# First-layer edge one-hots moved from VectorE to ScalarE in the sort-and-count phase, and the second batch of slot one-hots resized

A Trainium2 kernel in raw Bass, reviewed for correctness before it was run.

## The reference

~~~python
import numpy as np
import jax
import jax.numpy as jnp
def _softmax(x, axis=-1):
    return jax.nn.softmax(x, axis=axis)
def _gelu(x):
    return jax.nn.gelu(x, approximate=True)
def _silu(x):
    return jax.nn.silu(x)
def _sigmoid(x):
    return jax.nn.sigmoid(x)
def _layernorm(x, axis=-1, eps=1e-05):
    m = jnp.mean(x, axis=axis, keepdims=True)
    v = jnp.var(x, axis=axis, keepdims=True)
    return (x - m) / jnp.sqrt(v + eps)
def _scatter_add(tgt, idx, src, axis=0):
    return tgt.at[idx].add(src)
def _segment_sum(src, seg, n):
    return jax.ops.segment_sum(src, seg, n)
kernel_name = 'mk_gnn_resnorm_d4_gnn_r8_a3efae'
def setup_inputs(seed: int=0):
    np.random.seed(seed)
    _w = jnp.asarray
    def _rec_inputs():
        import jax
        import jax.numpy as jnp
        _gk = jax.random.key(seed)
        x = -0.000202 + 1 * jax.random.normal(jax.random.fold_in(_gk, 1), (6250, 128), jnp.float32)
        _s = jax.random.randint(jax.random.fold_in(_gk, 2), (50000,), 0, 6250, jnp.int32)
        _d = jax.random.randint(jax.random.fold_in(_gk, 3), (50000,), 0, 6250, jnp.int32)
        _loop = jnp.arange(6250, dtype=jnp.int32)
        src = jnp.concatenate([_s, _d, _loop])
        dst = jnp.concatenate([_d, _s, _loop])
        _o = jnp.argsort(dst, stable=True)
        src = src[_o]
        dst = dst[_o]
        edge_attr_64 = 0.000167468 + 1.0002 * jax.random.normal(jax.random.fold_in(_gk, 11), (106250, 64), jnp.float32)
        edge_weight = jax.random.uniform(jax.random.fold_in(_gk, 13), (106250,), jnp.float32, 0.0, 0.999998)
        return (x, src, dst, edge_attr_64, edge_weight)
    x, src, dst, edge_attr_64, edge_weight = _rec_inputs()
    def _L0_gnn_setup():
        import jax, jax.numpy as jnp
        import numpy as np
        N_NODES = 6250
        N_EDGES = 80000
        NODE_DIM = 128
        EDGE_DIM = 64
        HIDDEN_DIM = 128
        key = jax.random.key(seed)
        ks = jax.random.split(key, 12)
        x = jax.random.normal(ks[0], (N_NODES, NODE_DIM), dtype=jnp.float32)
        edge_index = jax.random.randint(ks[1], (2, N_EDGES), 0, N_NODES, dtype=jnp.int64)
        edge_attr = jax.random.normal(ks[2], (N_EDGES, EDGE_DIM), dtype=jnp.float32)
        fan1 = NODE_DIM + EDGE_DIM
        W1 = jax.random.normal(ks[3], (HIDDEN_DIM, fan1), dtype=jnp.float32) / np.sqrt(fan1)
        b1 = jnp.zeros((HIDDEN_DIM,), dtype=jnp.float32)
        W2 = jax.random.normal(ks[4], (HIDDEN_DIM, HIDDEN_DIM), dtype=jnp.float32) / np.sqrt(HIDDEN_DIM)
        b2 = jnp.zeros((HIDDEN_DIM,), dtype=jnp.float32)
        Wih = jax.random.normal(ks[5], (3 * NODE_DIM, HIDDEN_DIM), dtype=jnp.float32) / np.sqrt(HIDDEN_DIM)
        bih = jnp.zeros((3 * NODE_DIM,), dtype=jnp.float32)
        Whh = jax.random.normal(ks[6], (3 * NODE_DIM, NODE_DIM), dtype=jnp.float32) / np.sqrt(NODE_DIM)
        bhh = jnp.zeros((3 * NODE_DIM,), dtype=jnp.float32)
        return {'x': x, 'edge_index': edge_index, 'edge_attr': edge_attr, 'W1': W1, 'b1': b1, 'W2': W2, 'b2': b2, 'Wih': Wih, 'bih': bih, 'Whh': Whh, 'bhh': bhh}
    _L0_gnn_all = _L0_gnn_setup()
    _L0_gnn_in = {k: v for k, v in _L0_gnn_all.items() if k in ('W1', 'b1', 'W2', 'b2', 'Wih', 'bih', 'Whh', 'bhh')}
    del _L0_gnn_all
    def _L1_gnn_setup():
        import jax, jax.numpy as jnp
        import numpy as np
        def _augment_edges(edge_index, num_nodes):
            src0, dst0 = (edge_index[0], edge_index[1])
            loop = jnp.arange(num_nodes, dtype=edge_index.dtype)
            src = jnp.concatenate([src0, dst0, loop])
            dst = jnp.concatenate([dst0, src0, loop])
            return (src, dst)
        key = jax.random.key(seed)
        k1, k2, k3 = jax.random.split(key, 3)
        N, E, D_IN, D_OUT = (12500, 125000, 128, 128)
        x = jax.random.normal(k1, (N, D_IN), dtype=jnp.float32)
        edge_index = jax.random.randint(k2, (2, E), 0, N, dtype=jnp.int64)
        W = jax.random.normal(k3, (D_OUT, D_IN), dtype=jnp.float32) * (1.0 / np.sqrt(D_IN))
        bias = jnp.zeros((D_OUT,), dtype=jnp.float32)
        return {'x': x, 'edge_index': edge_index, 'W': W, 'bias': bias, 'num_nodes': N}
    _L1_gnn_all = _L1_gnn_setup()
    _L1_gnn_in = {k: v for k, v in _L1_gnn_all.items() if k in ('W', 'bias')}
    del _L1_gnn_all
    def _L2_gnn_setup():
        import jax, jax.numpy as jnp
        import numpy as np
        N = 6250
        E = 100000
        D_IN = 128
        D_OUT = 128
        key = jax.random.key(seed)
        k1, k2, k3 = jax.random.split(key, 3)
        seq = jax.random.normal(k1, (N, D_IN), dtype=jnp.float32)
        edge_index = jax.random.randint(k2, (2, E), 0, N, dtype=jnp.int32)
        W = jax.random.normal(k3, (D_IN, D_OUT), dtype=jnp.float32) * (1.0 / np.sqrt(D_IN))
        b = jnp.zeros((D_OUT,), dtype=jnp.float32)
        prelu_w = jnp.full((1,), 0.25, dtype=jnp.float32)
        return {'seq': seq, 'edge_index': edge_index, 'W': W, 'b': b, 'prelu_w': prelu_w}
    _L2_gnn_all = _L2_gnn_setup()
    _L2_gnn_in = {k: v for k, v in _L2_gnn_all.items() if k in ('W', 'b', 'prelu_w')}
    del _L2_gnn_all
    def _L3_gnn_setup():
        import jax, jax.numpy as jnp
        import numpy as np
        N_NODES = 6250
        N_EDGES = 100000
        IN_C, HID, OUT_C = (128, 256, 128)
        def _gcn_norm(edge_index, edge_weight, n_nodes):
            loop = jnp.arange(n_nodes, dtype=edge_index.dtype)
            src = jnp.concatenate([edge_index[0], loop])
            dst = jnp.concatenate([edge_index[1], loop])
            w = jnp.concatenate([edge_weight, jnp.ones((n_nodes,), edge_weight.dtype)])
            deg = jax.ops.segment_sum(w, dst, num_segments=n_nodes)
            dinv = jnp.where(deg > 0, deg ** (-0.5), 0.0)
            norm = dinv[src] * w * dinv[dst]
            return (src, dst, norm)
        def _gcn_conv(x, W, b, src, dst, norm, n_nodes):
            m = x @ W
            msg = m[src] * norm[:, None]
            out = jax.ops.segment_sum(msg, dst, num_segments=n_nodes)
            return out + b
        key = jax.random.key(seed)
        ks = jax.random.split(key, 10)
        x = jax.random.normal(ks[0], (N_NODES, IN_C), dtype=jnp.float32)
        edge_index = jax.random.randint(ks[1], (2, N_EDGES), 0, N_NODES, dtype=jnp.int64)
        edge_weight = jax.random.uniform(ks[2], (N_EDGES,), dtype=jnp.float32)
        def glorot(k, fan_in, fan_out):
            lim = (6.0 / (fan_in + fan_out)) ** 0.5
            return jax.random.uniform(k, (fan_in, fan_out), minval=-lim, maxval=lim, dtype=jnp.float32)
        W1 = glorot(ks[3], IN_C, HID)
        b1 = jnp.zeros((HID,), jnp.float32)
        W2 = glorot(ks[4], HID, HID)
        b2 = jnp.zeros((HID,), jnp.float32)
        W3 = glorot(ks[5], HID, OUT_C)
        b3 = jnp.zeros((OUT_C,), jnp.float32)
        return {'x': x, 'edge_index': edge_index, 'edge_weight': edge_weight, 'W1': W1, 'b1': b1, 'W2': W2, 'b2': b2, 'W3': W3, 'b3': b3}
    _L3_gnn_all = _L3_gnn_setup()
    _L3_gnn_in = {k: v for k, v in _L3_gnn_all.items() if k in ('W1', 'b1', 'W2', 'b2', 'W3', 'b3')}
    del _L3_gnn_all
    return {'x': x, 'src': src, 'dst': dst, 'edge_attr_64': edge_attr_64, 'edge_weight': edge_weight, 'L0_gnn_W1': _L0_gnn_in['W1'], 'L0_gnn_b1': _L0_gnn_in['b1'], 'L0_gnn_W2': _L0_gnn_in['W2'], 'L0_gnn_b2': _L0_gnn_in['b2'], 'L0_gnn_Wih': _L0_gnn_in['Wih'], 'L0_gnn_bih': _L0_gnn_in['bih'], 'L0_gnn_Whh': _L0_gnn_in['Whh'], 'L0_gnn_bhh': _L0_gnn_in['bhh'], 'L1_gnn_W': _L1_gnn_in['W'], 'L1_gnn_bias': _L1_gnn_in['bias'], 'L2_gnn_W': _L2_gnn_in['W'], 'L2_gnn_b': _L2_gnn_in['b'], 'L2_gnn_prelu_w': _L2_gnn_in['prelu_w'], 'L3_gnn_W1': _L3_gnn_in['W1'], 'L3_gnn_b1': _L3_gnn_in['b1'], 'L3_gnn_W2': _L3_gnn_in['W2'], 'L3_gnn_b2': _L3_gnn_in['b2'], 'L3_gnn_W3': _L3_gnn_in['W3'], 'L3_gnn_b3': _L3_gnn_in['b3']}
def reference(x, src, dst, edge_attr_64, edge_weight, L0_gnn_W1, L0_gnn_b1, L0_gnn_W2, L0_gnn_b2, L0_gnn_Wih, L0_gnn_bih, L0_gnn_Whh, L0_gnn_bhh, L1_gnn_W, L1_gnn_bias, L2_gnn_W, L2_gnn_b, L2_gnn_prelu_w, L3_gnn_W1, L3_gnn_b1, L3_gnn_W2, L3_gnn_b2, L3_gnn_W3, L3_gnn_b3):
    import jax
    import jax.numpy as jnp
    def _L0_gnn_ref(x, edge_index, edge_attr, W1, b1, W2, b2, Wih, bih, Whh, bhh):
        import jax, jax.numpy as jnp
        import numpy as np
        N_NODES = 6250
        N_EDGES = 80000
        NODE_DIM = 128
        EDGE_DIM = 64
        HIDDEN_DIM = 128
        src, dst = (edge_index[0], edge_index[1])
        msg_in = jnp.concatenate([x[src], edge_attr], axis=-1)
        h = jax.nn.relu(msg_in @ W1.T + b1)
        messages = h @ W2.T + b2
        agg = jax.ops.segment_sum(messages, dst, num_segments=x.shape[0])
        gi = agg @ Wih.T + bih
        gh = x @ Whh.T + bhh
        i_r, i_z, i_n = jnp.split(gi, 3, axis=-1)
        h_r, h_z, h_n = jnp.split(gh, 3, axis=-1)
        r = jax.nn.sigmoid(i_r + h_r)
        z = jax.nn.sigmoid(i_z + h_z)
        n = jnp.tanh(i_n + r * h_n)
        return (1.0 - z) * n + z * x
    def _L1_gnn_ref(x, edge_index, W, bias, num_nodes):
        import jax, jax.numpy as jnp
        import numpy as np
        def _augment_edges(edge_index, num_nodes):
            src0, dst0 = (edge_index[0], edge_index[1])
            loop = jnp.arange(num_nodes, dtype=edge_index.dtype)
            src = jnp.concatenate([src0, dst0, loop])
            dst = jnp.concatenate([dst0, src0, loop])
            return (src, dst)
        src, dst = _augment_edges(edge_index, num_nodes)
        ones = jnp.ones(dst.shape[0], dtype=x.dtype)
        deg = jax.ops.segment_sum(ones, dst, num_segments=num_nodes)
        dis = jnp.where(deg > 0, jax.lax.rsqrt(jnp.maximum(deg, 1.0)), 0.0)
        norm = dis[src] * dis[dst]
        messages = x[src] * norm[:, None]
        agg = jax.ops.segment_sum(messages, dst, num_segments=num_nodes)
        out = agg @ W.T + bias
        return jax.nn.relu(out)
    def _L2_gnn_ref(seq, edge_index, W, b, prelu_w):
        import jax, jax.numpy as jnp
        import numpy as np
        N = 6250
        E = 100000
        D_IN = 128
        D_OUT = 128
        n = seq.shape[0]
        xW = seq @ W
        loop = jnp.arange(n, dtype=edge_index.dtype)
        row = jnp.concatenate([edge_index[0], loop])
        col = jnp.concatenate([edge_index[1], loop])
        deg = jax.ops.segment_sum(jnp.ones_like(col, dtype=xW.dtype), col, num_segments=n)
        dinv = jnp.where(deg > 0, jax.lax.rsqrt(deg), 0.0)
        norm = dinv[row] * dinv[col]
        msg = xW[row] * norm[:, None]
        out = jax.ops.segment_sum(msg, col, num_segments=n)
        out = out + b
        return jnp.where(out > 0, out, prelu_w[0] * out)
    def _L3_gnn_ref(x, edge_index, edge_weight, W1, b1, W2, b2, W3, b3):
        import jax, jax.numpy as jnp
        import numpy as np
        N_NODES = 6250
        N_EDGES = 100000
        IN_C, HID, OUT_C = (128, 256, 128)
        def _gcn_norm(edge_index, edge_weight, n_nodes):
            loop = jnp.arange(n_nodes, dtype=edge_index.dtype)
            src = jnp.concatenate([edge_index[0], loop])
            dst = jnp.concatenate([edge_index[1], loop])
            w = jnp.concatenate([edge_weight, jnp.ones((n_nodes,), edge_weight.dtype)])
            deg = jax.ops.segment_sum(w, dst, num_segments=n_nodes)
            dinv = jnp.where(deg > 0, deg ** (-0.5), 0.0)
            norm = dinv[src] * w * dinv[dst]
            return (src, dst, norm)
        def _gcn_conv(x, W, b, src, dst, norm, n_nodes):
            m = x @ W
            msg = m[src] * norm[:, None]
            out = jax.ops.segment_sum(msg, dst, num_segments=n_nodes)
            return out + b
        n = x.shape[0]
        src, dst, norm = _gcn_norm(edge_index, edge_weight, n)
        h = jax.nn.relu(_gcn_conv(x, W1, b1, src, dst, norm, n))
        h = jax.nn.relu(_gcn_conv(h, W2, b2, src, dst, norm, n))
        return _gcn_conv(h, W3, b3, src, dst, norm, n)
    edge_index = jnp.stack([src, dst])
    x = _layernorm(x + _L0_gnn_ref(x, edge_index, edge_attr_64, L0_gnn_W1, L0_gnn_b1, L0_gnn_W2, L0_gnn_b2, L0_gnn_Wih, L0_gnn_bih, L0_gnn_Whh, L0_gnn_bhh), axis=-1)
    x = _layernorm(x + _L1_gnn_ref(x, edge_index, L1_gnn_W, L1_gnn_bias, 6250), axis=-1)
    x = _layernorm(x + _L2_gnn_ref(x, edge_index, L2_gnn_W, L2_gnn_b, L2_gnn_prelu_w), axis=-1)
    x = _layernorm(x + _L3_gnn_ref(x, edge_index, edge_weight, L3_gnn_W1, L3_gnn_b1, L3_gnn_W2, L3_gnn_b2, L3_gnn_W3, L3_gnn_b3), axis=-1)
    return x
_drawn_inputs = setup_inputs
def setup_inputs(seed=0):
    import zlib
    import numpy as np
    out = dict(_drawn_inputs(seed))
    spreads = {'L0_gnn_b1': (0.0, 0.1),
     'L0_gnn_b2': (0.0, 0.1),
     'L0_gnn_bih': (0.0, 0.521),
     'L0_gnn_bhh': (0.0, 0.708),
     'L1_gnn_bias': (0.0, 0.1),
     'L2_gnn_b': (0.0, 0.1),
     'L3_gnn_b1': (0.0, 0.1),
     'L3_gnn_b2': (0.0, 0.1),
     'L3_gnn_b3': (0.0, 0.1)}
    factors = {'edge_weight': 3.372}
    for name, (base, spread) in spreads.items():
        noise = np.random.default_rng([zlib.crc32(name.encode()), seed]).standard_normal(out[name].shape)
        drawn = base * np.exp(spread * noise) if base else spread * noise
        out[name] = jnp.asarray(drawn.astype(out[name].dtype))
    for name, factor in factors.items():
        out[name] = (out[name] * factor).astype(out[name].dtype)
    return out
~~~

## The kernel before

This version passed the check below.

Parts that the change does not touch are left out, as marked.

~~~python
from contextlib import ExitStack
import concourse.bass as bass
from concourse import mybir
P = 128
N = 6250
E = 106250
FD = 128
ED = 64
HID = 256
NB = (N + P - 1) // P
NP = NB * P
TS = 16
STEPS = -(-E // (P * TS))
T = STEPS * TS
TR = -(-T // P) * P
TH = 4
W = 64
HS = T // TH
RING = 8
PAD_NODE = N
CB = 7
CHUNKS = NB // CB
EPS = 1e-5
VT = 20
NK = (NB + 1) // 2
NV = 5
SUBS = -(-NK // 2)
HALF = 7
SORT_AT = 4
STAGES = 3
GB = 4
GROUPS = -(-NB // GB)
QB = 4
QS = [(j, min(QB, NB - j)) for j in range(0, NB, QB)]
ROOT_AT = (3, 7, 10, len(QS) - 1)
CHK = 7
CHKS = NB // CHK
LOWS = (16, 24)
LAP = 4 * GB * P
PER_GROUP = 17
EARLY_BY, LATE_BY = 1, 18
FAR = 1e6
# ... lines 43 to 47 left out
ALU = mybir.AluOpType
ACT = mybir.ActivationFunctionType
AX = mybir.AxisListType
# ... lines 51 to 66 left out
def taken_gathered(pool, sem, value):
    pool.wait_ge(sem, value)
    pool.dma_reset(range(sem.num, sem.num + 1))
    pool.sem_clear(sem)
def per_row(col, n):
    return col.unsqueeze(2).to_broadcast([col.shape[0], col.shape[1], n])
def twice(col):
# ... lines 74 to 76 left out
def per_row_pairs(pairs, n):
    return pairs.unsqueeze(2).to_broadcast([pairs.shape[0], pairs.shape[1], n // 2, 2])
def per_block(row, k):
    return row.unsqueeze(1).to_broadcast([row.shape[0], k, row.shape[1]])
def reg_loop(eng, n, body):
    with eng.Fori(0, n) as i:
        body(i)
def build(nc, a, out):
    with ExitStack() as ctx:
        def sb(name, shape, dt=F32, c=ctx):
            return c.enter_context(nc.sbuf_tensor(name, shape, dt))
        def ps(name, shape, c):
            return c.enter_context(nc.psum_tensor(name, shape, F32))
        phase_sems = []
        def sem(name):
            phase_sems.append(nc.alloc_semaphore(name=name))
# ... lines 93 to 98 left out
        p_table = nc.dram_tensor("p_table", [NP, FD], F32).ap()
        tables = [nc.dram_tensor(f"x_table{i}", [NP, 3 * FD], BF16).ap() for i in range(2)]
        tables += [nc.dram_tensor("x_table2", [NP, FD], F32).ap()]
        h_table = nc.dram_tensor("h_table", [NP, HID], F32).ap()
        m_table = nc.dram_tensor("m_table", [NP, FD], F32).ap()
        counts_fwd = nc.dram_tensor("counts_fwd", [NB, P, NP], BF16).ap()
        counts_rev = nc.dram_tensor("counts_rev", [NB, P, NP], BF16).ap()
        weights_fwd = nc.dram_tensor("weights_fwd", [NB, P, NP], F32).ap()
        deg_planes = nc.dram_tensor("deg_planes", [3, NP], BF16).ap()
        left_rec = nc.dram_tensor("left_rec", [P, T, 8], F32).ap()
        left_sum = nc.dram_tensor("left_sum", [P, 2, NP], F32).ap()
# ... lines 110 to 160 left out
        with ExitStack() as c:
# ... lines 162 to 171 left out
            with ExitStack() as c0:
# ... lines 173 to 216 left out
                XQ = 4
                SPLIT_BEFORE = (5, 9)
                xt_in = [sem(f"xt_in{q}") for q in range(XQ)]
                PG = [(j, min(4, NB - j)) for j in range(0, NB, 4)]
                x_cut = [min(NB, 4 * -(-len(PG) * q // XQ)) * P for q in range(XQ + 1)]
                p_cut = [0, 4, 7, 10, len(PG)]
                with nc.Block() as block:
# ... lines 224 to 287 left out
                    def _(dve):
                        chain = Chain(dve, a_dve)
                        V = nc.vector
                        V.memset(ones[:], 1.0).then_inc(ones_done, 1)
                        V.memset(zero[:], 0.0).then_inc(ones_done, 1)
                        dve.wait_ge(iotas, 2)
                        V.tensor_copy(iota_row[:], iota_i[:, 0:P]).then_inc(row_ready, 1)
                        dve.wait_ge(row_ready, 1)
                        chain.step(V.tensor_copy(row_f[:], row_i[:]))
# ... lines 297 to 360 left out
                        chain.step(V.scalar_tensor_tensor(out=tmp_f[:], in0=tmp_f[:], scalar=float(LATE_BY), in1=src_f[:],
                                                          op0=ALU.is_lt, op1=ALU.mult))
                        chain.step(V.tensor_scalar(in_low[:], local0[:], float(W), None, ALU.is_lt))
                        chain.step(V.tensor_tensor(tmp_f[:], tmp_f[:], in_low[:], ALU.mult))
                        chain.step(V.tensor_copy(near_low[:], tmp_f[:]))
# ... lines 366 to 369 left out
                        for q, up_to in enumerate(LOWS):
# ... lines 371 to 375 left out
                            chain.step(V.scalar_tensor_tensor(out=low_local[q][:], in0=in_low[:, 0:n], scalar=FAR,
                                                              in1=local0[:, 0:n], op0=ALU.mult, op1=ALU.add))
                            if q == 1:
                                chain.step(V.tensor_scalar(low_first[q][:], first_i[:, 0:low_steps[q]], LAP - 1, None,
# ... lines 380 to 389 left out
                    def _(pe):
                        pe.wait_ge(ones_done, 2)
                        pe.wait_ge(diags_done, 2)
                        for q in range(2):
                            for b in range(TR // P):
                                mm = nc.tensor.matmul(ps_rep[:, q, b * P:(b + 1) * P], ones[:], diag[:, q, b, :],
                                                      start=True, stop=True)
                        mm.then_inc(rep_done, 1)
# ... lines 398 to 412 left out
                        pe.wait_ge(begin_ready, 1)
                        nc.tensor.matmul(ps_begin, ones[0:NB, :], begin_d[:], start=True,
                                         stop=True).then_inc(begin_done, 1)
            x_room = x[:].rearrange("p b f -> p (b f)")
            rec = rows_a[:, 0:T * 8].rearrange("p (t q) -> p t q", q=8)
            xt_early = [rows_a[:, 5 * 3 * CB * FD // 2 + h * CB * P:5 * 3 * CB * FD // 2 + (h + 1) * CB * P] for h in range(2)]
            key = sb("key", [P, VT], F32, c)
            rank = sb("rank", [P, VT], F32, c)
            rank_s = sb("rank_s", [P, VT], F32, c)
            rank_b = sb("rank_b", [P, VT], BF16, c)
            in_pair = sb("in_pair", [P, VT, NK + 1], BF16, c)
            picked = sb("picked", [P, VT, NK], F32, c)
            at_rank = sb("at_rank", [P, P, VT], BF16, c)
            spread = sb("spread", [P, VT, NV, NK + 1], BF16, c)
            vals_2 = sb("vals_2", [P, VT, NV, 2], BF16, c)
            pair_sum = sb("pair_sum", [P, VT // 4 - 1, 2, NK + 1], BF16, c)
            group_sum = sb("group_sum", [P, VT // 4 - 1, NK + 1], BF16, c)
            slots = sb("slots", [P, 2, NV + 1, NK + 1, 2], BF16, c)
            hot_s = sb("hot_s", [P, 2, 2 * HALF, 2 * P], BF16, c)
            arena = rows_a[:].bitcast(BF16)
            hot_d = arena[:, 0:4 * P * HALF].rearrange("p (h k c) -> p h k c", h=2, c=P)
            hot_w = arena[:, 4 * P * HALF:16 * P * HALF].rearrange("p (h v k c) -> p h v k c", h=2, v=3, c=P)
            ring = x_room[:, 0:RING * TH * FD].rearrange("p (q e) -> p q e", q=RING)
            msg = x_room[:, RING * TH * FD:(RING + 4) * TH * FD].rearrange("p (q e) -> p q e", q=4)
            edge = rows_a[0:ED + 1, 8 * P * HALF:8 * P * HALF + 4 * TH * P].rearrange("p (h e) -> p h e", h=2)
            hot = sb("hot", [P, 4, TH, W], F32, c)
            st_cnt = sb("st_cnt", [P, STAGES, 2, 4 * P], BF16, c)
            st_wt = sb("st_wt", [P, STAGES, 4 * P], F32, c)
            deg_in = sb("deg_in", [P, NB, 4], F32, c)
            deg_out = sb("deg_out", [P, NB], F32, c)
            self_c = sb("self_c", [P, NB], F32, c)
            self_w = sb("self_w", [P, NB], F32, c)
            deg = sb("deg", [P, 4, NB], F32, c)
            ps_sort = ps("ps_sort", [P, 512], c)
            ps_deg = ps("ps_deg", [P, 512], c)
            ps_mat = ps("ps_mat", [P, 3, 512], c)
            pm = ps("pm", [P, 2, TH * FD], c)
            pa = ps("pa", [P, 512], c)
            b_dve, pair_ready, ranked, lots_ready = sem("b_dve"), sem("pair_ready"), sem("ranked"), sem("lots_ready")
            sorted_, sort_read, slots_ready = sem("sorted"), sem("sort_read"), sem("slots_ready")
            hot_d_ready = sem("hot_d_ready")
            groups_ready = sem("groups_ready")
            hots_ready, filled, evicted = sem("hots_ready"), sem("filled"), sem("evicted")
            gathered = [sem(f"gathered{q}") for q in range(RING)]
            edge_in = [sem(f"edge_in{h}") for h in range(2)]
            edge_mul, pre_done, msg_done, passed = sem("edge_mul"), sem("pre_done"), sem("msg_done"), sem("passed")
            hot_ready, step_sum, added = sem("hot_ready"), sem("step_sum"), sem("added")
            staged_out = [sem(f"staged_out{q}") for q in range(STAGES)]
            rec_copied, rec_moved, nodes_in, xt_ahead = sem("rec_copied"), sem("rec_moved"), sem("nodes_in"), sem("xt_ahead")
            count_ready, counted = sem("count_ready"), sem("counted")
            UN = NB * SUBS
            NARROW = LOWS[0]
            def fills_before(u):
                return min(u, NARROW) * SUBS + max(u - NARROW, 0) * (NK + SUBS)
            def fill_of(u, s, part):
                return fills_before(u) + (s if u < NARROW else 3 * s + min(part, len(sub_pairs(s))))
            def fills_of_batch(u, h):
                return fill_of(u, HALF, 0) if h == 0 else fills_before(u + 1)
            def hots_before(u):
                return min(u, NARROW) * 2 + max(u - NARROW, 0) * 8
            def stores(n):
                return 1 if n // SUBS < NARROW else 3
            def place(u, s):
                if u < NARROW:
                    return None if s % 2 else u * (SUBS // 2 + 1) + s // 2
                return NARROW * (SUBS // 2 + 1) + (u - NARROW) * SUBS + s
            EVENTS = HS + 4
            at_place = {(e * place(NB, 0)) // (EVENTS + 2): e for e in range(EVENTS)}
# ... lines 481 to 486 left out
            def sub_pairs(s):
                return [k for k in (2 * s, 2 * s + 1) if k < NK]
            def sub_cols(s):
                return min(4 * P, NP - s * 4 * P)
            def batch_of(n):
                u, s = divmod(n, SUBS)
                return (2 * u, 2 * s) if s < HALF else (2 * u + 1, 2 * (s - HALF))
            with nc.Block() as block:
                @block.vector
                def _(dve):
                    chain = Chain(dve, b_dve)
                    V = nc.vector
                    tile0 = {}
                    ticks = [0]
                    def sort_keys(u):
                        tile0[u] = dve.value_load(begin_i[0:1, u:u + 1], min_val=0, max_val=T - VT)
                        at = bass.ds(tile0[u], VT)
                        chain.step(V.scalar_tensor_tensor(out=key[:], in0=dst_blk[:, at], scalar=iota_row[:, u:u + 1],
                                                          in1=pair2[:, at], op0=ALU.not_equal, op1=ALU.add))
                        V.tensor_tensor(in_pair[:], per_block(iota_two[:], VT), per_row(key[:], NK + 1),
                                        ALU.is_equal).then_inc(pair_ready, 1)
                        dve.wait_ge(pair_ready, u + 1)
                        pair_4 = in_pair[:, 0:VT - 4, :].rearrange("p (g t) k -> p g t k", t=4)
# ... lines 510 to 512 left out
                    def sort_ranks(u):
# ... lines 514 to 516 left out
                        V.tensor_copy(vals_2[:], twice(vals[:, at]))
                        chain.step(V.tensor_tensor(picked[:], in_pair[:, :, 0:NK],
                                                   ps_sort[:, 0:VT * NK].rearrange("p (t k) -> p t k", k=NK), ALU.mult))
                        chain.step(V.tensor_reduce(rank[:], picked[:], AX.X, ALU.add))
                        chain.step(V.tensor_tensor(rank_s[:], in_pair[:, :, NK], dst_row[:, at], ALU.mult))
                        chain.step(V.tensor_tensor(rank_b[:], rank[:], rank_s[:], ALU.add))
                        V.tensor_tensor(at_rank[:], num_r[:], per_block(rank_b[:], P),
                                        ALU.is_equal).then_inc(lots_ready, 1)
                        tick()
                        V.tensor_tensor(spread[:].rearrange("p t v (k e) -> p t v k e", e=2),
                                        in_pair[:].rearrange("p t (k e) -> p t k e", e=2).unsqueeze(2).to_broadcast(
                                            [P, VT, NV, (NK + 1) // 2, 2]),
                                        vals_2[:].unsqueeze(3).to_broadcast([P, VT, NV, (NK + 1) // 2, 2]),
                                        ALU.mult).then_inc(lots_ready, 1)
                        chain.step(V.tensor_scalar(rank_s[:], rank_b[:], float(P), None, ALU.is_lt))
                        chain.step(V.scalar_tensor_tensor(out=rank_s[:], in0=dst_blk[:, at], scalar=iota_row[:, u:u + 1],
                                                          in1=rank_s[:], op0=ALU.is_equal, op1=ALU.mult))
                        chain.step(V.tensor_tensor(placed[:, at], placed[:, at], rank_s[:], ALU.add))
                        tick()
                    def sort_out(u):
                        dve.wait_ge(sorted_, u + 1)
                        found = ps_sort[:, 0:NV * (NK + 1)].rearrange("p (v k) -> p v k", v=NV)
                        V.tensor_copy(slots[:, u % 2, 0:NV], twice(found)).then_inc(slots_ready, 1)
                        V.tensor_copy(self_c[:, u:u + 1], found[:, 0, NK:NK + 1])
                        V.tensor_reduce(self_w[:, u:u + 1], found[:, 2:NV, NK:NK + 1].rearrange("p v k -> p k v"), AX.X,
                                        ALU.add).then_inc(sort_read, 1)
                        dve.wait_ge(slots_ready, 2 * u + 1)
                        V.tensor_scalar(slots[:, u % 2, NV], slots[:, u % 2, 1], 0.0, None,
                                        ALU.is_gt).then_inc(slots_ready, 1)
                    def one_hots(u, h):
                        m = 2 * u + h
                        n = 2 * HALF if h == 0 else NK + 1 - 2 * HALF
                        ks = slice(2 * HALF * h, 2 * HALF * h + n)
                        if h == 0:
                            dve.wait_ge(slots_ready, 2 * u + 1)
                        if u:
                            dve.wait_ge(filled, fills_of_batch(u - 1, h))
                        V.tensor_tensor(in_pairs(hot_s[:, h, 0:n, :]), in_pairs(per_block(iota_256[:], n)),
                                        per_row_pairs(slots[:, u % 2, 0, ks], 2 * P), ALU.is_equal).then_inc(hots_ready, 1)
                        tick()
                        V.tensor_tensor(in_pairs(hot_d[:, h, 0:n, :]), in_pairs(per_block(iota_up[:], n)),
                                        per_row_pairs(slots[:, u % 2, 1, ks], P),
                                        ALU.is_equal).then_inc(hot_d_ready, 1)
                        tick()
                        if u < NARROW:
                            return
                        dve.wait_ge(hot_d_ready, m + 1)
                        for v in range(3):
                            V.tensor_tensor(in_pairs(hot_w[:, h, v, 0:n, :]), in_pairs(hot_d[:, h, 0:n, :]),
                                            per_row_pairs(slots[:, u % 2, 2 + v, ks], P), ALU.mult).then_inc(hots_ready, 1)
                            tick()
                    def message_sum(j):
                        if j >= 4:
                            dve.wait_ge(step_sum, j // 2 - 1)
                        V.tensor_tensor(hot[:, j % 4], per_block(iota_row[:, 0:W], TH),
                                        per_row(local0[:, j * TH:(j + 1) * TH], W), ALU.is_equal).then_inc(hot_ready, 1)
                        dve.wait_ge(gathered[j % RING], 16 * TH * (j // RING + 1))
                        dve.wait_ge(edge_mul, j + 1)
                        V.tensor_tensor(msg[:, j % 4], pm[:, j % 2], ring[:, j % RING], ALU.add).then_inc(pre_done, 1)
                    def add_sums(i):
                        ats = [dve.value_load(first_i[0:1, 2 * i + h:2 * i + h + 1], min_val=0, max_val=NP) for h in range(2)]
                        if i:
                            dve.wait_ge(added, i)
                        dve.wait_ge(step_sum, i + 1)
                        to = [acc[:, bass.ds(at, W)] for at in ats]
                        chain.step(V.tensor_tensor(to[0], to[0], pa[:, 0:W], ALU.add))
                        V.tensor_tensor(to[1], to[1], pa[:, W:2 * W], ALU.add).then_inc(added, 1)
                    def tick():
                        e = behind(ticks[0], 5, 8)
                        ticks[0] += 1
                        if e is not None:
                            if e < HS:
                                message_sum(e)
                            if e >= 4 and e % 2 == 0:
                                add_sums((e - 4) // 2)
                    sort_keys(0)
                    sort_ranks(0)
# ... lines 594 to 620 left out
                    V.tensor_copy(deg_in[:], ps_deg[:, 64:64 + 4 * NB].rearrange("p (u v) -> p u v", v=4))
                    dve.wait_ge(added, HS // 2)
                    scratch = hot_s[:].rearrange("p h j c -> p (h j c)").bitcast(F32)
                    node_f = scratch[:, 0:T]
# ... lines 625 to 630 left out
                    for q, part in ((5, far5), (6, far6)):
                        chain.step(V.scalar_tensor_tensor(out=rec[:, :, q], in0=part, scalar=FAR, in1=open_,
                                                          op0=ALU.mult, op1=ALU.add))
                    chain.step(V.tensor_scalar(far5, local0[:], float(W), FAR, ALU.is_lt, ALU.mult))
                    chain.step(V.tensor_tensor(rec[:, :, 3], far5, node_f, ALU.add))
                    chain.step(V.tensor_copy(far6, src_i[:]))
# ... lines 637 to 647 left out
                def _(pe):
# ... lines 649 to 723 left out
                    def sum_part(i):
                        pe.wait_ge(msg_done, 2 * i + 2)
                        pe.wait_ge(hot_ready, 2 * i + 2)
                        if i:
                            pe.wait_ge(added, i)
                        for h in range(2):
                            j = 2 * i + h
                            for t in range(TH):
                                mm = nc.tensor.matmul(pa[:, h * W:(h + 1) * W], msg[:, j % 4, t * FD:(t + 1) * FD],
                                                      hot[:, j % 4, t, :], start=(t == 0), stop=(t == TH - 1))
                        mm.then_inc(step_sum, 1)
                    def first_layer(u, s):
                        e = at_place.get(place(u, s))
# ... lines 737 to 741 left out
                    DEG = 64 + 4 * NB
                    nc.tensor.matmul(ps_deg[:, 0:DEG], zero[:, 0:P], zero[:, 0:DEG], start=True, stop=False)
                    ranks(0)
                    sort(0)
                    ranks(1)
                    for u in range(NB):
                        for s in range(HALF):
                            if s == SORT_AT and u + 1 < NB:
                                sort(u + 1)
                            blocks(u * SUBS + s)
                            first_layer(u, s)
                        for s in range(HALF, SUBS):
                            blocks(u * SUBS + s)
                            if s == HALF + 2 and u + 2 < NB:
                                ranks(u + 2)
                            first_layer(u, s)
                    nc.tensor.matmul(ps_deg[:, 0:DEG], zero[:, 0:P], zero[:, 0:DEG], start=False, stop=True).then_inc(filled, 1)
                    pe.wait_ge(count_ready, 1)
                    nc.tensor.matmul(ps_sort[:, 0:4], ones[:], total[:, 0:4], start=True, stop=True).then_inc(counted, 1)
                @block.scalar
                def _(act):
                    for n in range(UN):
                        (u, s), q = divmod(n, SUBS), n % STAGES
                        w = sub_cols(s)
                        if n >= STAGES:
                            act.wait_ge(staged_out[q], 16 * sum(stores(i) for i in range(q, n, STAGES)))
                        for j, k in enumerate(sub_pairs(s)):
                            f = fill_of(u, s, j)
                            if u < NARROW:
                                break
                            act.wait_ge(filled, f + 1)
                            n_col = min(2 * P, NP - k * 2 * P)
                            nc.scalar.copy(st_cnt[:, q, :, j * 2 * P:j * 2 * P + n_col], ps_mat[:, f % 3, :].rearrange(
                                "p (d c) -> p d c", d=2)[:, :, 0:n_col]).then_inc(evicted, 1)
                        f = fill_of(u, s, 2)
                        act.wait_ge(filled, f + 1)
                        to = st_cnt[:, q, 1, 0:w] if u < NARROW else st_wt[:, q, 0:w]
                        nc.scalar.copy(to, ps_mat[:, f % 3, 0:w]).then_inc(evicted, 1)
                        if place(u, s) is not None:
                            e = behind(place(u, s), 4, 6)
                            if e is not None and e < HS:
                                act.wait_ge(pre_done, e + 1)
                                nc.scalar.activation(msg[:, e % 4], msg[:, e % 4], ACT.Relu).then_inc(msg_done, 1)
                    act.wait_ge(filled, fills_before(NB) + 1)
                    nc.scalar.copy(rec[:, :, 7], weight[:]).then_inc(rec_copied, 1)
                    act.wait_ge(rec_copied, 1)
                @block.gpsimd
                def _(pool):
                    for j in range(HS):
                        if j >= RING:
                            wait_apart(pool, pre_done, j - RING + 1, passed)
                        for t in range(TH):
                            pool.indirect_dma_start(
                                ring[:, j % RING, t * FD:(t + 1) * FD], None, p_table,
                                bass.IndirectOffsetOnAxis(src_i[:, j * TH + t:j * TH + t + 1].bitcast(U32), 0)
                            ).then_inc(gathered[j % RING], 16)
                    pool.wait_ge(filled, fills_before(NB) + 1)
                    nc.gpsimd.tensor_copy(rec[:, :, 0].bitcast(I32), src_i[:]).then_inc(rec_moved, 1)
                    nc.gpsimd.tensor_copy(rec[:, :, 1].bitcast(I32), dst_i[:]).then_inc(rec_moved, 1)
                    pool.wait_ge(rec_moved, 2)
                @block.sync
                def _(sp):
                    def edges(i):
                        if i >= 2:
                            sp.wait_ge(edge_mul, 2 * i - 2)
# ... lines 807 to 821 left out
                    for q in range(STAGES):
                        sp.wait_ge(staged_out[q], 16 * sum(stores(i) for i in range(q, UN, STAGES)))
                    sp.wait_ge(added, HS // 2)
                    sp.dma_start(x[:], a["x_nodes"]).then_inc(nodes_in, 16)
                    sp.wait_ge(edge_mul, HS)
# ... lines 827 to 832 left out
            with ExitStack() as c2:
# ... lines 834 to 857 left out
                with nc.Block() as block:
# ... lines 859 to 909 left out
                    def _(dve):
                        chain = Chain(dve, d_dve)
                        V = nc.vector
                        free_at_first(dve, rest_read)
                        def a_tile(v, t):
# ... lines 915 to 921 left out
                            for q in range(3):
                                V.tensor_scalar(hot2[:, q, :], iota_row[:], near[:, q:q + 1], None,
                                                ALU.is_equal).then_inc(rest_hot, 1)
                            taken_by(dve, rest_got, 1)
                            taken_by(dve, rest_mul, 1)
# ... lines 927 to 964 left out
        with ExitStack() as c:
# ... lines 966 to 986 left out
            LAST = len(QS)
            ROUNDS = LAST + 9
# ... lines 989 to 992 left out
            with nc.Block() as block:
# ... lines 994 to 1074 left out
                def _(dve):
                    chain = Chain(dve, d_dve)
                    V = nc.vector
                    for i in range(ROUNDS):
# ... lines 1079 to 1113 left out
                        if 0 <= i - 7 < LAST:
# ... lines 1115 to 1123 left out
                            chain.step(V.tensor_tensor(xc, xc, per_row(spread2[:, 0, j:j + nb], FD), ALU.mult))
                            V.tensor_tensor(y3[:, g % 3, 0:nb], xc, per_row(dis1[:, j:j + nb], FD), ALU.mult).then_inc(y_scaled, 1)
        clear_sems()
        edge_ctx.close()
# ... lines 1128 to 1130 left out
        def layer(name, kind, K, Fo, given, mats, self_n, dis_in, bias, dis_out, wts, table, table_out, made, stored, slots,
# ... lines 1132 to 1136 left out
            MDT = F32 if exact else BF16
# ... lines 1138 to 1152 left out
            FIRST, LATER = 1, (3, 5)
# ... lines 1154 to 1177 left out
            TASKS = len(tasks)
            ENDS = starts[-1] + 5
# ... lines 1180 to 1183 left out
            FINISH = 1 if kind in ("hidden", "hidden2") else 2
            RL = 3 if two else 4
            HL = 2 if two else 4
            pas = 1 if two else 3
            with ExitStack() as c:
                mat = sb(f"mat_{name}", [P, slots, GB, CHK, P], MDT, c)
                REVS = 3
# ... lines 1191 to 1246 left out
                EARLY = 2 if exact else CHKS + 1
# ... lines 1248 to 1262 left out
                with nc.Block() as block:
# ... lines 1264 to 1287 left out
                    def _(pool):
# ... lines 1289 to 1304 left out
                        def rows_of_step(j):
                            if j >= RL:
                                wait_apart(pool, planes_ready if exact else step_sum, j - RL + 1, passed)
                            for t in range(TH):
                                pool.indirect_dma_start(
# ... lines 1310 to 1319 left out
                    def _(pe):
# ... lines 1321 to 1340 left out
                        def half_step(j):
                            pe.wait_ge(hot_ready, j + 1)
                            if exact:
                                pe.wait_ge(planes_ready, j + 1)
                            else:
                                pe.wait_ge(gathered[j % RL], 16 * TH * (j // RL + 1))
                            if j >= pas:
                                pe.wait_ge(added, j - pas + 1)
                            for k in range(K):
                                for t in range(TH):
                                    for v in range(3):
                                        rows = split[:, j % 2, v, t, k * P:(k + 1) * P] if exact else ring[:, j % RL, t, v * P:(v + 1) * P]
                                        mm = nc.tensor.matmul(pa[:, j % pas, k * W:(k + 1) * W], rows, hot[:, j % HL, t, :],
                                                              start=(t == 0 and v == 0), stop=(t == TH - 1 and v == 2))
                            mm.then_inc(step_sum, 1)
                        def chunk(n):
                            p, ch = divmod(n, CHKS)
# ... lines 1358 to 1449 left out
                    def _(act):
# ... lines 1451 to 1470 left out
                        def high(j):
                            act.wait_ge(gathered[j % RL], 16 * TH * (j // RL + 1))
                            if j >= 2:
                                act.wait_ge(step_sum, j - 1)
                            for t in range(TH):
                                part = nc.scalar.activation(split[:, j % 2, 0, t, :], ring[:, j % RL, t, :], ACT.Copy,
# ... lines 1477 to 1500 left out
                        for n in range(ENDS):
# ... lines 1502 to 1506 left out
                            for f, piece in at_task(n):
# ... lines 1508 to 1517 left out
                                if kind in ("relu", "prelu", "last") and piece == 2:
                                    act.wait_ge(act_in, 2 * f + 1)
                                    nc.scalar.activation(t1[:, 0:nb, 0:FD], y2[:, f % ys, 0:nb], ACT.Square).then_inc(act_out, 1)
                                if kind in ("relu", "prelu", "last") and piece == 3:
                                    act.wait_ge(act_in, 2 * f + 2)
# ... lines 1523 to 1528 left out
                    def _(dve):
                        chain = Chain(dve, d_dve)
                        V = nc.vector
                        def rest():
                            rounds, tiles = rest_counts(dve)
                            free_at_first(dve, rest_read)
                            def a_round(v):
                                def a_tile(t):
# ... lines 1537 to 1542 left out
                                    for q in range(kinds):
                                        V.tensor_scalar(hot2[:, q, :], iota_row[:], near[:, q:q + 1],
                                                        rec_t[:, 7:8] if weighted else 1.0,
                                                        ALU.is_equal, ALU.mult).then_inc(rest_hot, 1)
                                reg_loop(dve, tiles, a_tile)
                                taken_by(dve, rest_round, 1)
# ... lines 1549 to 1554 left out
                        def low_hots(j):
                            ts = slice(j * TH, (j + 1) * TH)
                            if j >= HL:
                                dve.wait_ge(step_sum, j - HL + 1)
                            V.tensor_tensor(hot[:, j % HL], per_block(iota_row[:, 0:W], TH), per_row(low_loc[:, ts], W),
                                            ALU.is_equal).then_inc(hot_ready, 1)
                        def off_high(j):
                            dve.wait_ge(high_ready, j + 1)
# ... lines 1563 to 1571 left out
                        def add_sums(j):
                            at = dve.value_load(low_at[0:1, j:j + 1], min_val=0, max_val=span)
                            if j:
                                dve.wait_ge(added, j)
                            dve.wait_ge(step_sum, j + 1)
                            to = acc[:, :, bass.ds(at, W)]
                            V.tensor_tensor(to, to, pa[:, j % pas, 0:K * W].rearrange("p (k c) -> p k c", c=W),
                                            ALU.add).then_inc(added, 1)
                        def own_rows(f):
                            nb, js = blocks_in(tasks[f]), nodes_of(tasks[f])
# ... lines 1582 to 1585 left out
                            if not exact:
                                mark = V.tensor_tensor(own[:, f % 2, 0:nb, :], x[:, js, :], per_row(dis_in[:, js], FD), ALU.mult)
                            mark.then_inc(self_ready, 1)
                        def add_rev(n):
                            nb = blocks_in(products[n // CHKS])
# ... lines 1591 to 1596 left out
                        def take(f, b):
# ... lines 1598 to 1603 left out
                            if is_low(g):
                                chain.step(mark)
                                dve.wait_ge(added, min(low_js, PER_GROUP * g + LATE_BY))
                                at = g * GB * P % span
                                mark = V.tensor_tensor(s, s, acc[:, :, at:at + nb * P], ALU.add)
                            mark.then_inc(taken, 1)
                            if is_low(g) and lows == 1 and (g + 1) * GB < low_n:
                                dve.wait_ge(taken, f + 1)
                                dve.wait_ge(added, sum(len(js) for js in beside[:starts[f]]))
                                end = at + nb * P
                                if end == span:
# ... lines 1615 to 1617 left out
                        def finish(f):
# ... lines 1619 to 1624 left out
                            V.tensor_tensor(y, pc[:, f % pcs, 0:nb * Fo].rearrange("p (b f) -> p b f", f=Fo),
                                            per_row(dis_in[:, js], Fo), ALU.mult).then_inc(conv_read, 1)
                            dve.wait_ge(conv_read, f + 1)
                            chain.step(V.tensor_tensor(y, y, per_block(bias, nb), ALU.add))
                            if kind == "hidden":
                                chain.step(V.tensor_scalar(y, y, 0.0, None, ALU.max))
                                V.tensor_tensor(made[:, js, :], y, per_row(dis_out[:, js], Fo), ALU.mult).then_inc(rows_ready, 1)
                                return
                            if two:
# ... lines 1634 to 1644 left out
                            chain.step(V.tensor_scalar(s_sum, s_sum, 1.0 / FD, None, ALU.mult))
                            V.tensor_tensor(y, y, per_row(s_sum, FD), ALU.subtract).then_inc(act_in, 1)
                        def finish_norm(f):
                            nb, js = blocks_in(tasks[f]), nodes_of(tasks[f])
# ... lines 1649 to 1660 left out
                            if kind == "prelu":
                                V.tensor_tensor(made[:, js, :], xc, per_row(dis_out[:, js], FD), ALU.mult).then_inc(rows_ready, 1)
                                return
                            chain.step(V.tensor_tensor(y, xc, per_row(dis_out[:, js], FD), ALU.mult))
# ... lines 1665 to 1670 left out
                        def finish_wide(f):
                            nb, js = blocks_in(tasks[f]), nodes_of(tasks[f])
                            dve.wait_ge(wide_done, f + 1)
                            V.tensor_tensor(made[:, js, :], pw[:, 0:nb * P].rearrange("p (b f) -> p b f", f=FD),
                                            per_row(dis_out[:, js], FD), ALU.mult).then_inc(rows_ready, 1)
                        chain.step(V.memset(acc[:], 0.0))
                        for j in range(HL - 1):
# ... lines 1678 to 1725 left out
def kernel(**inputs):
# ... lines 1727 to 1765 left out
    for name, v in arrays.items():
        v = np.ascontiguousarray(v)
        given[f"in_{name}"] = v
        aps[name] = nc.dram_tensor(f"in_{name}", v.shape, mybir.dt.from_np(v.dtype), kind="ExternalInput").ap()
    out = nc.dram_tensor("out", (N, FD), F32, kind="ExternalOutput").ap()
# ... lines 1771 to 1774 left out
~~~

## The change

The change takes work off VectorE in the phase that sorts edges into slots and runs the first message layer. The one-hot `hot` that scatters messages into a 64-wide window is now made on ScalarE: a Square of `local0 - iota` goes into a new scratch tile `off`, and a Relu of `1 - off` turns it into 1 on a match and 0 elsewhere. The second half of `one_hots` also covers only the `NK` real pair slots and leaves out the self-edge slot, whose sums `sort_out` takes directly.

~~~diff
--- before.py
+++ after.py
@@ -435,8 +435,9 @@
             ring = x_room[:, 0:RING * TH * FD].rearrange("p (q e) -> p q e", q=RING)
             msg = x_room[:, RING * TH * FD:(RING + 4) * TH * FD].rearrange("p (q e) -> p q e", q=4)
             edge = rows_a[0:ED + 1, 8 * P * HALF:8 * P * HALF + 4 * TH * P].rearrange("p (h e) -> p h e", h=2)
             hot = sb("hot", [P, 4, TH, W], F32, c)
+            off = sb("off", [P, TH, W], F32, c)
             st_cnt = sb("st_cnt", [P, STAGES, 2, 4 * P], BF16, c)
             st_wt = sb("st_wt", [P, STAGES, 4 * P], F32, c)
             deg_in = sb("deg_in", [P, NB, 4], F32, c)
             deg_out = sb("deg_out", [P, NB], F32, c)
@@ -455,9 +456,9 @@
             hots_ready, filled, evicted = sem("hots_ready"), sem("filled"), sem("evicted")
             gathered = [sem(f"gathered{q}") for q in range(RING)]
             edge_in = [sem(f"edge_in{h}") for h in range(2)]
             edge_mul, pre_done, msg_done, passed = sem("edge_mul"), sem("pre_done"), sem("msg_done"), sem("passed")
-            hot_ready, step_sum, added = sem("hot_ready"), sem("step_sum"), sem("added")
+            hot_ready, step_sum, added, off_ready = sem("hot_ready"), sem("step_sum"), sem("added"), sem("off_ready")
             staged_out = [sem(f"staged_out{q}") for q in range(STAGES)]
             rec_copied, rec_moved, nodes_in, xt_ahead = sem("rec_copied"), sem("rec_moved"), sem("nodes_in"), sem("xt_ahead")
             count_ready, counted = sem("count_ready"), sem("counted")
             UN = NB * SUBS
@@ -544,9 +545,9 @@
                         V.tensor_scalar(slots[:, u % 2, NV], slots[:, u % 2, 1], 0.0, None,
                                         ALU.is_gt).then_inc(slots_ready, 1)
                     def one_hots(u, h):
                         m = 2 * u + h
-                        n = 2 * HALF if h == 0 else NK + 1 - 2 * HALF
+                        n = 2 * HALF if h == 0 else NK - 2 * HALF
                         ks = slice(2 * HALF * h, 2 * HALF * h + n)
                         if h == 0:
                             dve.wait_ge(slots_ready, 2 * u + 1)
                         if u:
@@ -567,10 +568,8 @@
                             tick()
                     def message_sum(j):
                         if j >= 4:
                             dve.wait_ge(step_sum, j // 2 - 1)
-                        V.tensor_tensor(hot[:, j % 4], per_block(iota_row[:, 0:W], TH),
-                                        per_row(local0[:, j * TH:(j + 1) * TH], W), ALU.is_equal).then_inc(hot_ready, 1)
                         dve.wait_ge(gathered[j % RING], 16 * TH * (j // RING + 1))
                         dve.wait_ge(edge_mul, j + 1)
                         V.tensor_tensor(msg[:, j % 4], pm[:, j % 2], ring[:, j % RING], ALU.add).then_inc(pre_done, 1)
                     def add_sums(i):
@@ -759,8 +758,17 @@
                     pe.wait_ge(count_ready, 1)
                     nc.tensor.matmul(ps_sort[:, 0:4], ones[:], total[:, 0:4], start=True, stop=True).then_inc(counted, 1)
                 @block.scalar
                 def _(act):
+                    def edge_hots(j):
+                        if j >= 4:
+                            act.wait_ge(step_sum, j // 2 - 1)
+                        for t in range(TH):
+                            mark = nc.scalar.activation(off[:, t, :], iota_row[:, 0:W], ACT.Square, scale=-1.0,
+                                                        bias=local0[:, j * TH + t:j * TH + t + 1])
+                        mark.then_inc(off_ready, 1)
+                        act.wait_ge(off_ready, j + 1)
+                        nc.scalar.activation(hot[:, j % 4], off[:], ACT.Relu, scale=-1.0, bias=ones[:, 0:1]).then_inc(hot_ready, 1)
                     for n in range(UN):
                         (u, s), q = divmod(n, SUBS), n % STAGES
                         w = sub_cols(s)
                         if n >= STAGES:
@@ -781,8 +789,9 @@
                             e = behind(place(u, s), 4, 6)
                             if e is not None and e < HS:
                                 act.wait_ge(pre_done, e + 1)
                                 nc.scalar.activation(msg[:, e % 4], msg[:, e % 4], ACT.Relu).then_inc(msg_done, 1)
+                                edge_hots(e)
                     act.wait_ge(filled, fills_before(NB) + 1)
                     nc.scalar.copy(rec[:, :, 7], weight[:]).then_inc(rec_copied, 1)
                     act.wait_ge(rec_copied, 1)
                 @block.gpsimd
~~~

## The check

The check is the build for the chip, then a run in the instruction-level simulator with its race detector on. The run must end, and the outputs must be finite and agree with the reference within bounds. The ways it can end:

A. it passes
B. a data race: two accesses to the same memory (SBUF, PSUM or DRAM) that nothing orders, a PSUM bank conflict among them
C. a semaphore race: a wait that different increments can meet, or an increment or clear that is not ordered with a wait and can change what the wait sees
D. deadlock or hang: instructions wait on each other for ever, whether the build finds the cycle, the simulator stops, or the run times out
E. NaN or inf turns up in an output or on the way
F. wrong values: finite, but they differ from the reference by more than the check allows
G. a read of memory that was never written or still holds another tile's data, or an access out of bounds
H. the build refuses the kernel: no space, an operand or instruction that the hardware rules do not allow, or a check of the builder such as low-precision accumulation
I. the chip stops the program with an error

## The review, before the run

**`hot` (4 slots, now ACT to PE).** Slot `j % 4` was last read for `j-4` by `sum_part(j//2 - 2)`, which raises `step_sum` to `j//2 - 1`. `edge_hots` waits for exactly that with `act.wait_ge(step_sum, j // 2 - 1)`. PE reads after `pe.wait_ge(hot_ready, 2 * i + 2)`. There is still one increment per `j`, over the same `e < HS` events that produce `msg_done`. VectorE no longer writes `hot`, so `hot_ready` has one producer.

**Deadlock.** ACT runs `edge_hots(e)` after `act.wait_ge(pre_done, e + 1)`. VectorE raises that count only after its own retained `step_sum >= j//2 - 1` wait, so the ACT wait is already met. PE waits for `msg_done` and `hot_ready` at the same count, and both now come from the same ACT event, one right after the other. No new cycle appears. `tick()` counts and places are unchanged.

**`off` (one slot, ACT only).** The four Squares are followed by one increment and `act.wait_ge(off_ready, j + 1)`, so the same-engine read-after-write is ordered. `high(j)` in the layer code likewise runs a group of TH activations. The VectorE code also relies on a later instruction's completion covering an earlier one (`vals_2`).

The write-after-read is the least trusted place. The next Square overwrites `off`, and ACT never waits for the Relu that read it.
- There are 541 places and 214 event intervals, so events are 2 or 3 places apart.
- In wide blocks that is at least five `ps_mat` fills, and the three-bank eviction loop should then order the pair.
- In narrow blocks, two places across a block boundary can hold only three copies. The eviction chain then does not reach back to the Relu.
- What remains is ACT's in-order queue. The Trainium skill's TensorE page calls ACT strict FIFO, and an earlier read followed by a later write in one queue is the safe direction. Only a detector that demands a semaphore for this pair would object.

**Numerics.** `local0` appears to hold integer window offsets; the old code compared it for equality with `iota_row`. The first activation gives `(local0 - iota)^2`, which is 0 on a match and at least 1 otherwise. `Relu(1 - off)` is then exactly 1 or 0. Offsets up to about 6272 square to about 4e7, which is finite and harmless.

**Operands.** The bias columns are `[P, 1]`. `ones` and `zero` are used by PE in this same block, so `ones` is alive. `iota_row`, `ones` and `local0` are written in the earlier block and only read here. ACT also reaches its first read through `pre_done` from VectorE, the engine that wrote `iota_row` and `ones`. `off[:]` and `hot[:, j % 4]` are both `[P, 4, 64]`.

**`one_hots` length.** NB = 49, so NK = 25 and `2 * HALF` = 14. The second half shrinks from 12 to 11 entries, slots 14 to 24.
- `sub_pairs` admits only `k < NK`. Its last call, `s = 12`, yields `[24]`, which is entry 10 of half 1. Entry 11 is slot 25.
- Slot 25 is the self-edge slot, whose values `sort_out` takes from `found[:, ..., NK]` into `self_c` and `self_w`.
- A hidden degree matmul reading entry 11 would meet unwritten bytes. Self edges have their own sums, so that read would count them twice; it is unlikely.
- `scratch` reuses `hot_s` after the matmuls. `node_f` starts at its base and four T-wide planes (3328 words) would fit in its 3584.

**Space.** `off` costs 1024 bytes per partition. This phase aliases `x` and `rows_a` heavily, so SBUF looks busy. A rough sum from the visible shapes lands below the roughly 208 KiB usable, with little certainty because many allocations are not shown. PSUM is unchanged. One more semaphore is allocated and, through `sem()`, joins `phase_sems`.

**Semaphores.** `step_sum` gains a second waiter but keeps one producer. `off_ready` is raised and waited on by ACT alone, with counts rising by one per `j`.

Chances: A 0.70, B 0.12, C 0.01, D 0.03, E 0.01, F 0.04, G 0.02, H 0.06, I 0.01.

Forecast: A

## The result

The version failed with a data race.

~~~text
RaceCondition: Single-core race (core 0)
WRITE(off) without proper synchronization with prior op READ(off) which is Activation instruction #103, but this WRITE is only synchronized with Activation instructions through #102.
Prior Instruction I-26328 : ACT Activation wait:S[off_ready]>=7 out=[dt.float32@hot_set+512:[[1024, 128], [1, 256]]] in=[dt.float32@off_set:[[256, 128], [1, 256]], dt.float32@ones_set:[[128, 128], [1, 1]], -1, 0] func=ActivationFunctionType.Relu  update:S[hot_ready]++1
Current Instruction I-26341 : ACT Activation wait:S[step_sum]>=2 out=[dt.float32@off_set:[[256, 128], [1, 64]]] in=[dt.float32@iota_row_set:[[128, 128], [1, 64]], dt.float32@local0_set+28:[[832, 128], [1, 1]], -1, 0] func=ActivationFunctionType.Square 
~~~

## The repair

A later version passed the same check. Against the failing version:

~~~diff
--- before.py
+++ after.py
@@ -756,18 +756,20 @@
                             first_layer(u, s)
                     nc.tensor.matmul(ps_deg[:, 0:DEG], zero[:, 0:P], zero[:, 0:DEG], start=False, stop=True).then_inc(filled, 1)
                     pe.wait_ge(count_ready, 1)
                     nc.tensor.matmul(ps_sort[:, 0:4], ones[:], total[:, 0:4], start=True, stop=True).then_inc(counted, 1)
                 @block.scalar
                 def _(act):
                     def edge_hots(j):
                         if j >= 4:
                             act.wait_ge(step_sum, j // 2 - 1)
+                        if j:
+                            act.wait_ge(hot_ready, j)
                         for t in range(TH):
                             mark = nc.scalar.activation(off[:, t, :], iota_row[:, 0:W], ACT.Square, scale=-1.0,
                                                         bias=local0[:, j * TH + t:j * TH + t + 1])
                         mark.then_inc(off_ready, 1)
                         act.wait_ge(off_ready, j + 1)
                         nc.scalar.activation(hot[:, j % 4], off[:], ACT.Relu, scale=-1.0, bias=ones[:, 0:1]).then_inc(hot_ready, 1)
                     for n in range(UN):
                         (u, s), q = divmod(n, SUBS), n % STAGES
                         w = sub_cols(s)
~~~

## Why

**The fault.** `off` is a single-slot scratch tile on ScalarE. Each call of `edge_hots(j)` writes it with four Squares and reads it with one Relu:

`nc.scalar.activation(hot[:, j % 4], off[:], ACT.Relu, scale=-1.0, bias=ones[:, 0:1]).then_inc(hot_ready, 1)`

The next call's Squares overwrite the tile, and no wait in `edge_hots` covers that Relu. `off_ready` is raised by the fourth Square, so `act.wait_ge(off_ready, j + 1)` orders Squares before Relu within a trip. It says nothing about the Relu having finished.

**Which trips the tool caught.** The prior instruction waits for `off_ready>=7`, so `j + 1 = 7` and `j = 6`. It writes `hot_set+512`, which is slot 2 at 256 elements per slot, and 6 % 4 = 2. The current instruction reads `local0_set+28`, which is `j * TH + t` with `j = 7`, `t = 0`. It is therefore trip 7's first Square, against trip 6's Relu.

**What ScalarE had waited for.** The Square waits for `step_sum>=2`, since 7 // 2 - 1 = 2. That is PE's `sum_part(1)`, whose wait on `hot_ready` asked for 4. Trip 6's Relu makes `hot_ready` 7. The Relu directly follows its fourth Square on ScalarE, so "only synchronized with Activation instructions through #102" fits the `off_ready` wait reaching that Square and nothing reaching the Relu at #103.

**Why earlier trips went through.** Other waits order the pair by accident. Evictions go through three `ps_mat` banks (`f % 3`), so the wait for one fill should vouch for the copy three fills earlier. PE's side of that wait is left out. If four copies separate a Relu from the next Square, the fourth one's wait covers the first copy, and with it the earlier Relu. With three copies the cover stops at the copy before that trip's message Relu, short of the Relu that reads `off`.

NB = 49 and SUBS = 13, so narrow blocks have seven places each, on even `s`. Two places within a block hold four copies. Two places across a block boundary hold the copies at `s` = 11, 12, 0 (from `s` = 10) or at `s` = 0, 1, 2 (from `s` = 12), and both cases give three. Event places are `e * 541 // 214`: 0, 2, 5, 7, 10, 12, 15, 17.

`behind` is left out. If it delays by four places here, trips 0 to 7 fall at 4, 6, 9, 11, 14, 16, 19, 21. Place 19 is block 2, `s` = 10, and place 21 is block 3, `s` = 0. That is the first two-place gap across a boundary, which matches the report. This part is inference.

**The repair.** It adds only:

`if j: act.wait_ge(hot_ready, j)` (two lines in the source)

Only the Relu raises `hot_ready`, once per trip. The value `j` is therefore reached only when trip `j-1`'s Relu has completed, so its read of `off` is ordered before the new Squares. The wait cannot deadlock, because that Relu is earlier in the same queue. This is a real ordering on every trip, so it cures the race as the checker defines it. The repaired version passed.

**Unrelated lines.** The shorter `n = 2 * HALF if h == 0 else NK - 2 * HALF`, the removal of the VectorE compare and the slots of `hot` are unchanged by the repair, which passed. A second slot for `off` might also have served, with its own distance check (not run).

**Not settled.** The tool reports one pair. How many later pairs were also unordered, and what the extra wait costs, is not shown.

## On a chip

Probably only the checker objects: the Trainium skill's TensorE page describes ScalarE's queue as strict FIFO, and by the code several copies and the message Relu run between the Relu's read and the Square's write. The ScalarE page reports that back-to-back ACTIVATEs overlap by about 93 ns, and nothing shown measures a write after a read on that engine, so harm is unlikely rather than excluded.

## The review in hindsight

The review found the exact pair and the exact gap, then chose A. It wrote that in narrow blocks "two places across a block boundary can hold only three copies. The eviction chain then does not reach back to the Relu." The step that decided the forecast came next: "What remains is ACT's in-order queue", followed by "the safe direction. Only a detector that demands a semaphore for this pair would object."

The statement is true; the error was in the weight, since 0.12 for B took it as likely that the race detector credits an engine's queue order for a write after a read. The check was a run with that detector on, so the question was what the detector accepts, not whether the silicon would misbehave.

The changed code gave a hint the other way, though not proof. `edge_hots` itself waits on `off_ready`, a semaphore raised by its own engine, to order two ScalarE instructions. Only the read-before-write side lacked such a wait. With the eviction chain reckoned to fall short by one copy, no printed line of code closed the suspicion, and B deserved far more than 0.12.

The checks of `hot`, deadlock, numerics, operand shapes, space and the shortened `one_hots` are consistent with the repaired version passing with those lines unchanged.

## What to carry to other kernels

When a change adds a single-slot scratch tile that one engine both writes and reads in a loop, check two orders: write before read within a trip, and that read before the next trip's write. Here the race detector did not accept queue order alone for the second, though both instructions were on ScalarE. Waits meant for other buffers may cover the pair on most trips, so count the shortest gap, especially where blocks meet. Check that each trip's first write comes after a wait that covers the last reader of the trip before (on its count or on that of a later compute instruction of that engine), or after an explicit drain.
